# A change to a kernel

A Trainium2 kernel in raw Bass. Each change is traced through the code before it is run; then its result is given, and at the end why.

## The inputs

The reference program's inputs, by name, type and shape:

~~~text
L0_attn_x: float32 [4, 1024, 128]
L0_attn_conv_w: float32 [3, 128]
L0_attn_W_bc: float32 [128, 32]
L0_attn_b_bc: float32 [32]
L0_attn_W_dt: float32 [128, 8]
L0_attn_b_dt: float32 [8]
L0_attn_W_dtp: float32 [8, 128]
L0_attn_b_dtp: float32 [128]
L0_attn_A_log: float32 [128, 16]
L0_attn_Dcoeff: float32 [128]
L0_ffn_w_gate: float32 [352, 128]
L0_ffn_w_up: float32 [352, 128]
L0_ffn_w_down: float32 [128, 352]
~~~

## The kernel

This version passes the check below. Parts that the changes do not touch are left out, as marked.

~~~python
import concourse.bass as bass
from concourse import mybir
from contextlib import ExitStack
fp32 = mybir.dt.float32
bf16 = mybir.dt.bfloat16
u16 = mybir.dt.uint16
ALU = mybir.AluOpType
ACT = mybir.ActivationFunctionType
AX = mybir.AxisListType
BATCH, LENGTH, D = 4, 1024, 128
N = 16
RANK = 8
INNER = 352
UNIT = 512
UNITS = BATCH * LENGTH // UNIT
TILES = UNIT // 128
STATES = 4
E = 128 // STATES
QUADS = D // E
SETS = N // STATES
GROUPS = SETS * QUADS
# ... lines 22 to 24 left out
PAIRS = GROUPS // 2
SET_PAIRS = QUADS // 2
DECAYS = 3
def bank_of(unit, k):
    return 1 if unit == UNITS - 1 and k == GROUPS - 1 else (GROUPS * (unit - UNITS + 1) + k) % DECAYS
BANK_OF = [bank_of(i // GROUPS, i % GROUPS) for i in range(UNITS * GROUPS)]
BANK_FREE = [max([j + 1 for j in range(i) if BANK_OF[j] == BANK_OF[i]], default=0) for i in range(UNITS * GROUPS)]
DB = 2
# ... lines 33 to 43 left out
AT = {
    "pe x": 11, "pe conv": (13,), "pe z": 15, "pe B": (13, 1, 5, 10), "pe C": (5, 6, 8, 10),
    "pe sum": (8, 11, GROUPS, GROUPS), "pe r": 2, "pe xq": 12, "pe gate": (13, 13, 14, 14),
    "pe up": (15, 15, GROUPS, GROUPS), "pe hq": 4, "pe down": (7, 8), "act x": 12, "act window": 15,
    "act C": (4, 7, 9, 10), "act r": 0, "act r variance": 3, "act x1": 3, "act xq": 12, "act hq": 3,
    "act variance": 10, "act y": 11, "act x square": 7, "act h square": 7, "dve db": (15, 3, 7, 11), "dve dtx": 1,
    "dve tiles": (GROUPS, GROUPS, GROUPS + 1, GROUPS + 1),
    "dve x quant": {0: (4, False), 1: (5, True), 2: (5, False), 5: (9, False)},
    "dve h quant": {0: (1, False), 1: (4, False), 2: (5, True), 5: (8, False)}, "pool x norm": 3, "pool xq": 8,
    "pool h norm": 4, "pool h sum": 13, "pool h codes": 15, "pool hq": GROUPS,
# ... lines 54 to 60 stand in the diff
    return NEAR if f.first == UNITS - 2 else AT
def prep_places(u):
# ... lines 63 to 68 stand in the diff
def spread_out(t):
    return t.rearrange("p (b a) -> p b a", a=1).broadcast_to([t.shape[0], t.shape[1], BLOCK])
class Unit:
    def __init__(self, first):
        self.first = first
    def at(self, each, more=0):
        return self.first * each + more
    def nth(self, each, more=0):
        return self.first // 2 * each + more
    def beyond(self, n):
        return self.first >= n
def run(step, tail):
    for i in range(UNITS):
        step(*(Unit(i + n) if 0 <= i + n < UNITS else None for n in (2, 1, 0, -1, -2, -3)), i % 2)
    tail(*(Unit(UNITS - n) for n in (1, 2, 3)), (UNITS - 1) % 2)
def later(s, a, k, ahead, p):
    k += ahead
    unit, k, p = (s, k, p) if k < GROUPS else (a, k - GROUPS, 1 - p)
    return (unit, k, p) if unit is not None else None
class Order:
    def __init__(self, engine, semaphore, per_unit):
        self.engine, self.semaphore, self.per_unit = engine, semaphore, per_unit
    def unit(self, u):
        self.u, self.n = u, 0
    def mark(self, instruction):
        self.n += 1
# ... lines 95 to 100 stand in the diff
    x_tiles = x.rearrange("b (h q p) d -> (b h) p q d", p=128, q=TILES)
    out_tiles = out.rearrange("b (h q p) d -> (b h) p q d", p=128, q=TILES)
    x_rows = x.rearrange("b l d -> d (b l)")
    ctx = ExitStack()
    with ctx:
        ctx.enter_context(nc.allow_non_contiguous_dma(reason="small weights by column; one row of x per unit"))
        def sb(name, shape, dt=fp32):
            return ctx.enter_context(nc.sbuf_tensor(name, shape, dt))
        def pb(name, shape):
            return ctx.enter_context(nc.psum_tensor(name, shape, fp32))
        def sem(name):
            return ctx.enter_context(nc.semaphore(name))
# ... lines 113 to 115 left out
        wbc_rep = sb("wbc_rep", [128, 2, SETS, 128])
        bbc_rep = sb("bbc_rep", [128, 2, SETS])
# ... lines 118 to 121 left out
        alog = sb("alog", [128, QUADS, N])
        bbc = sb("bbc", [128, 2 * N])
        table_in = sb("table_in", [128, 2])
        aexp = sb("aexp", [128, QUADS, N])
        aneg = sb("aneg", [128, QUADS, SETS])
# ... lines 127 to 140 left out
        u_feat = [sb(f"u_feat{h}", [128, UNIT]) for h in range(2)]
        tanh_c = sb("tanh_c", [128, UNIT])
        half_taps = sb("half_taps", [128, 3])
        dtx = sb("dtx", [128, 2, UNIT])
        dt_rep = [sb(f"dt_rep{h}", [128, QUADS, 2, UNIT]) for h in range(2)]
        c_rep = [sb(f"c_rep{h}", [128, SETS, UNIT]) for h in range(2)]
        db = [sb(f"db{j}", [128, QUADS, UNIT]) for j in range(DB)]
        states = [sb("states0", [128, GROUPS, UNIT]), sb("states1", [128, ODD_STATES, UNIT])]
        product = sb("product", [128, PRODUCTS, 2, UNIT])
        conv_0 = product[:, 0, 0, :]
        wdt_t, wdtp = (states[1][0:RANK, 3, i * D:(i + 1) * D] for i in range(2))
        r_feat = sb("r_feat", [128, UNIT])
        norm_bufs = [(sb(f"var{n}", [128, TILES]), sb(f"var_eps{n}", [128, TILES]), sb(f"rstd{n}", [128, TILES]))
                     for n in range(2)]
        x1 = [sb(f"x1_{h}", [128, TILES, D]) for h in range(X1)]
        xq = sb("xq", [128, TILES, D])
        xq_t = sb("xq_t", [128, UNIT])
# ... lines 158 to 163 stand in the diff
            def __init__(self, blocks, rows):
                self.amax, self.scale, self.inv = blocks
                self.norm, self.magic, self.square = rows
        ROW = 8
        def quant_buffers(name, width):
            blocks = width // BLOCK
            lines = blocks // ROW + (blocks // ROW + 1) % 2
            return Quant([sb(f"{name}_amax", [128, lines, ROW + 1])] +
# ... lines 172 to 200 left out
        ps_f2 = pb("ps_f2", [128, 512])
# ... lines 202 to 207 left out
        near_up = (ps_f2, ps_decay[0], ps_decay[1], ps_f2)
        last_r, last_r_twin, last_x_norm, last_scale = ps_decay[0], ps_y, ps_b, ps_y[:, 0:TILES * D // BLOCK]
        last_gate = (ps_f1, ps_b, ps_y, ps_decay[0])
        last_up = (ps_f2, ps_decay[2], ps_f2, ps_decay[2])
        last_turn = (ps_decay[1], ps_decay[2], ps_decay[2], ps_decay[1])
        last_order = (0, 1, 3, 2)
        last_down = (ps_f1, ps_f2, ps_y, ps_decay[0])
        in_bank = (0, TILES - 1)
        last_q = [tail_quant(i, last_gate[i][:, 0:INNER] if i in in_bank else tail_norm[:, i]) for i in range(TILES)]
        last_states = [states[1][:], dt_rep[0][:].rearrange("p c i t -> p (c i) t"), c_rep[0][:]]
        def groups(s, k, n):
            if s.first < UNITS - 1:
                t = states[s.first % 2]
# ... lines 221 to 226 left out
        def gate_bank(f, i):
            return near_gate[i] if f.first == UNITS - 2 else (ps_f1, ps_f2)[i % 2]
        def up_bank(f, i):
            return near_up[i] if f.first == UNITS - 2 else (ps_f1, ps_f2)[i % 2]
        taps_in = sem("taps_in")
        z_in = sem("z_in")
        vec_in = sem("vec_in")
        alog_in = sem("alog_in")
        w_in = sem("w_in")
        masks = sem("masks")
        conv_order = sem("conv_order")
        tap_diag_done = sem("tap_diag_done")
        conv_done = sem("conv_done")
# ... lines 240 to 245 stand in the diff
        z_weights = sem("z_weights")
        z_ready = sem("z_ready")
        scan_ready = sem("scan_ready")
        setup_order = sem("setup_order")
        wq_ready = sem("wq_ready")
        wt_ready = sem("wt_ready")
        wt_taken = sem("wt_taken")
        x_in = [sem(f"x_in{h}") for h in range(2)]
# ... lines 254 to 261 left out
        dt_in = [sem(f"dt_in{c}") for c in range(QUADS)]
        b_mm = sem("b_mm")
        decay_done = sem("decay_done")
        db_done = sem("db_done")
        scan_done = sem("scan_done")
# ... lines 267 to 281 left out
        xq_evac = sem("xq_evac")
# ... lines 283 to 323 left out
        def _(sp):
            def load(a, o):
                unit = a.at(1)
                if a.beyond(2):
# ... lines 328 to 330 left out
            def load_halo(a, o):
                row = a.at(UNIT, -1 if o else UNIT)
                if a.beyond(2):
                    sp.wait_ge(sum_done, a.at(SETS, 1 - 2 * SETS))
                halo = x_feat[1][:, 0:1] if o else x_feat[0][:, UNIT + 1:UNIT + 2]
                sp.dma_start(halo, x_rows[:, bass.ds(row, 1)]).then_inc(halo_in[o], 16)
            load(Unit(0), 0)
            sp.dma_start(taps[:], conv_w.rearrange("k d -> d k")).then_inc(taps_in, 16)
            load_halo(Unit(0), 0)
# ... lines 340 to 357 left out
            load(Unit(1), 1)
            load_halo(Unit(1), 1)
            def replicate(a, o, quarters=range(QUADS)):
                sp.wait_ge(dt_out, a.at(1, 1))
                sp.wait_ge(dtx_done, a.at(1, 1))
                for c in quarters:
                    for n in range(STATES):
                        sp.dma_start(dt_rep[o][n * E:(n + 1) * E, c], dtx[c * E:(c + 1) * E]).then_inc(dt_in[c], 16)
# ... lines 366 to 379 left out
            replicate(Unit(0), 0, (0, 2, 3))
# ... lines 381 to 390 left out
            for o in range(2):
                sp.wait_ge(stored[o], 16 * (UNITS // 2 + o))
        @block.scalar
        def _(act):
            channels = a_log.rearrange("(c a e) k -> c a e k", c=QUADS, a=1)
            for c in range(QUADS):
                act.dma_start(alog[:, c, :], channels[c].broadcast_to([STATES, E, N])).then_inc(alog_in, 16)
# ... lines 398 to 403 left out
            def decay(s, k, p):
                m, c = k // QUADS, k % QUADS
                if m == 0:
                    act.wait_ge(dt_in[c], s.at(16 * STATES, 16 * STATES))
                i = s.at(GROUPS, k)
                if BANK_FREE[i]:
                    act.wait_ge(scan_done, BANK_FREE[i])
                nc.scalar.activation(ps_decay[BANK_OF[i]][:], dt_rep[p][:, c, 0, :], ACT.Exp,
                                     scale=aneg[:, c, m:m + 1]).then_inc(decay_done, 1)
            def head(a):
# ... lines 414 to 417 left out
                act.wait_ge(alog_in, 16 * QUADS)
# ... lines 419 to 421 left out
                for n in range(STATES):
                    rows = slice(n * E, (n + 1) * E)
                    nc.scalar.activation(aneg[rows], aexp[rows].rearrange("p c (m n) -> p n c m", n=STATES)[:, n],
# ... lines 425 to 428 left out
                nc.scalar.activation(dtx[:, 0, :], ps_prep[:], ACT.Softplus, bias=bz[:]).then_inc(dt_out, 1)
                act.wait_ge(dtx_done, 1)
                act.wait_ge(dt_out, 1)
                for n in range(STATES):
                    act.dma_start(dt_rep[0][n * E:(n + 1) * E, 1], dtx[E:2 * E]).then_inc(dt_in[1], 16)
# ... lines 434 to 436 left out
                act.wait_ge(scan_ready, 1 + STATES)
# ... lines 438 to 441 left out
            def c_of_first(m):
                act.wait_ge(head_c, m + 1)
                nc.scalar.activation(c_rep[0][:, m, :], ps_y[:], ACT.Identity,
                                     bias=bbc_rep[:, 1, m:m + 1]).then_inc(head_c_done, 1)
            def setup_weights(slot):
                if slot == 7:
                    act.wait_ge(wt_ready, 1)
                    nc.scalar.activation(gate_t[:], ps_f1[:, 0:INNER], ACT.Copy, scale=CODE_SCALE).then_inc(wt_taken, 1)
                    act.wait_ge(wt_ready, 2)
                    nc.scalar.activation(up_t[:], ps_f2[:, 0:INNER], ACT.Copy, scale=CODE_SCALE).then_inc(wt_taken, 1)
                if slot == 10:
                    act.wait_ge(wt_ready, 3)
                    for j, (_, rows) in enumerate(CHUNKS):
                        nc.scalar.activation(down_t[0:rows, j, :], ps_f1[0:rows, j * D:(j + 1) * D], ACT.Copy,
                                             scale=CODE_SCALE / HIDDEN_SCALE).then_inc(wt_taken, 1)
            def x_of(a, o):
                act.wait_ge(prep_mm, a.at(PREP_MM, 1))
                if a.beyond(2):
                    act.wait_ge(sum_done, a.at(SETS, 1 - 2 * SETS))
                nc.scalar.activation(x_feat[o][:, 1:UNIT + 1], ps_prep[:], ACT.Copy).then_inc(prep_evac, 1)
# ... lines 462 to 469 stand in the diff
                    act.wait_ge(dt_in[c], a.at(16 * STATES))
                act.wait_ge(prep_mm, a.at(PREP_MM, 3))
                nc.scalar.activation(dtx[:, 0, :], ps_prep[:], ACT.Softplus, bias=bz[:]).then_inc(dt_out, 1)
                nc.scalar.activation(ps_prep[:], ps_prep[:], ACT.Softplus, bias=bz[:]).then_inc(dt_done, 1)
            def c_of(a, o, m):
                act.wait_ge(prep_mm, a.at(PREP_MM, 4 + m))
                if m == 0 and a.beyond(2):
                    act.wait_ge(product_done, a.at(PAIRS, -PAIRS))
                nc.scalar.activation(c_rep[o][:, m, :], ps_prep[:], ACT.Identity,
                                     bias=bbc_rep[:, 1, m:m + 1]).then_inc(prep_evac, 1)
            def silu_of(f, i):
                act.wait_ge(gate_mm, f.at(2 + TILES, 3 + i))
                if i == 0 and f.beyond(1):
# ... lines 483 to 498 left out
            def variance(u, n, tile, out=None):
                if u.beyond(1):
# ... lines 501 to 505 left out
            def rstd_of(u, n):
                var, log_var, rstd = norm_bufs[n]
                act.wait_ge(var_done[n], u.at(1, 1))
                nc.scalar.activation(log_var[:], var[:], ACT.Ln, bias=eps[:, 0:1]).then_inc(ln_done[n], 1)
# ... lines 510 to 513 left out
            def gate(f, slot):
                if slot == AT["act r"]:
                    act.wait_ge(sum_done, f.at(SETS, SETS))
                    nc.scalar.activation(r_feat[:], ps_y[:], ACT.Copy).then_inc(res_done, 1)
                if slot == AT["act xq"]:
                    act.wait_ge(gate_mm, f.at(2 + TILES, 2))
                    nc.scalar.activation(xq_t[:], ps_f1[:], ACT.Copy).then_inc(xq_evac, 1)
                if f.first == UNITS - 2 and slot == NEAR["act tables"]:
                    tables(SILU)
                if f.first == UNITS - 2 and 0 <= slot - NEAR["act tiles"] < TILES:
                    silu_of(f, slot - NEAR["act tiles"])
            def x1_of(f):
                act.wait_ge(rstd_done[0], f.at(1, 1))
                if f.beyond(X1):
                    act.wait_ge(down_mm, f.at(4, 4 - 4 * X1))
                for i in range(TILES):
                    last = nc.scalar.activation(x1[f.first % X1][:, i, :], r_tile(i), ACT.Copy,
                                                scale=norm_bufs[0][2][:, i:i + 1])
                last.then_inc(x1_done, 1)
            def square_x(f, norm):
                act.wait_ge(x_norm_done, f.at(1, 1))
                if f.beyond(1):
# ... lines 536 to 541 left out
            def down(h, o, slot, bank, rstd_here=False, out=None):
                for j in range(len(CHUNKS)):
                    if slot == AT["act hq"] + j:
                        rows = CHUNKS[j][1]
                        act.wait_ge(down_mm, h.at(4, 1 + j))
                        nc.scalar.activation(hq_t[0:rows, j, :], bank[0:rows, :], ACT.Copy).then_inc(hq_evac, 1)
# ... lines 548 to 554 left out
            def normalised(h, o, tile, n=1, uses=0):
                act.wait_ge(rstd_done[n], h.at(1, 1 + uses))
                if h.beyond(2):
                    act.wait_ge(stored[o], h.nth(16))
                for i in range(TILES):
                    last = nc.scalar.activation(
                        y_out[o][:, i * D:(i + 1) * D], tile(i), ACT.Copy, scale=norm_bufs[n][2][:, i:i + 1])
                last.then_inc(y_done, 1)
            def step(b, a, s, f, g, h, p):
                first = not s.beyond(1)
                for k in range(GROUPS):
# ... lines 566 to 571 stand in the diff
                        if k == FIRST["act x"]:
                            x_of(a, 1 - p)
                        if k == FIRST["act window"]:
                            window(a, 1 - p, None)
                        setup_weights(k)
                    if f is not None:
                        gate(f, k)
                    if f is not None and k == AT["act r variance"]:
                        act.wait_ge(gate_mm, f.at(2 + TILES, 1))
# ... lines 581 to 586 left out
                    if h is not None:
                        down(h, 1 - p, k, ps_f2, True)
                    if a is not None:
                        for m, slot in enumerate(prep_places(a)["act C"]):
# ... lines 591 to 598 left out
            def tail(f, g, h, p):
# ... lines 600 to 623 left out
                def finish(n):
                    var, log_var, rstd = (t[:, 2 * n:2 * n + 2] for t in norm_bufs[0])
                    act.wait_ge(last_var, 2 * n + 2)
                    nc.scalar.activation(log_var, var, ACT.Ln, bias=eps[:, 0:1]).then_inc(last_ln, 1)
# ... lines 628 to 638 left out
                act.wait_ge(sum_done, f.at(SETS, SETS))
# ... lines 640 to 648 left out
                for i in range(TILES):
                    last = nc.scalar.activation(x1[f.first % X1][:, i, :], r_of_last(i), ACT.Copy,
# ... lines 651 to 654 left out
                nc.scalar.activation(xq_t[:], last_r[:], ACT.Copy).then_inc(xq_evac, 1)
# ... lines 656 to 680 left out
            head(Unit(0))
            run(step, tail)
        @block.gpsimd
        def _(pool):
# ... lines 685 to 691 left out
            order_x, order_h = Order(pool, x_code_order, POOL_CODES), Order(pool, h_code_order, POOL_CODES)
            def times_c(s, j, p):
                pool.wait_ge(scan_done, s.at(GROUPS, 2 * j + 2))
                if j % SET_PAIRS == 0 and not s.beyond(1):
                    pool.wait_ge(head_c_done, j // SET_PAIRS + 1)
                elif j == 0:
                    pool.wait_ge(prep_evac, s.at(PREP_EVAC, PREP_EVAC))
                if j % SET_PAIRS == 0 and (s.beyond(1) or j >= PRODUCTS):
# ... lines 700 to 705 stand in the diff
                nc.gpsimd.tensor_tensor(var_eps[:], var[:], eps[:], ALU.add).then_inc(norm_order, 1)
                pool.wait_ge(norm_order, 1)
                nc.gpsimd.tensor_tensor(rstd[:], var_eps[:], power[:], ALU.pow).then_inc(rstd_done[0], 1)
            def code_sum(order, u, b, width, magic_done):
                order.unit(u)
                pool.wait_ge(magic_done, u.at(1, 1))
                order.mark(nc.gpsimd.tensor_tensor(b.norm[:, 0:width], b.norm[:, 0:width], b.magic[:, 0:width], ALU.add))
            def code_sub(order, b, width):
# ... lines 714 to 716 left out
            def gate(f, slot):
                if slot == AT["pool x norm"]:
                    pool.wait_ge(x_inv_done, f.at(1, 1))
                    nc.gpsimd.tensor_tensor(blocked(qx.norm[:]), blocked(flat(x1[f.first % X1][:])),
                                            spread_out(qx.inv[:, 0:TILES * D // BLOCK]), ALU.mult).then_inc(x_norm_done, 1)
                if slot == AT["pool xq"]:
# ... lines 723 to 725 left out
                    if f.beyond(1):
                        pool.wait_ge(gate_mm, f.at(2 + TILES, 2 - 2 - TILES))
                    nc.gpsimd.tensor_tensor(blocked(flat(xq[:])), blocked(qx.magic[:, 0:TILES * D]),
                                            spread_out(qx.scale[:, 0:TILES * D // BLOCK]), ALU.mult).then_inc(xq_done, 1)
            def quant(g, slot):
                if slot == AT["pool h norm"]:
                    pool.wait_ge(h_inv_done, g.at(1, 1))
                    nc.gpsimd.tensor_tensor(blocked(qh.norm[:]), blocked(flat(hidden[:])),
                                            spread_out(qh.inv[:]), ALU.mult).then_inc(h_norm_done, 1)
                if slot == AT["pool h sum"]:
                    code_sum(order_h, g, qh, TILES * INNER, h_magic_done)
                if slot == AT["pool h codes"]:
                    code_sub(order_h, qh, TILES * INNER)
                if slot == AT["pool hq"]:
                    order_h.need()
                    if g.beyond(1):
                        pool.wait_ge(down_mm, g.at(4, -1))
                    nc.gpsimd.tensor_tensor(blocked(flat(hq[:])), blocked(qh.magic[:]),
# ... lines 744 to 749 stand in the diff
                        quant(g, k)
                    if a is None and k == GROUPS - 1 and AT["pool hq"] >= GROUPS:
                        quant(g, AT["pool hq"])
                    if h is not None:
                        quant(h, k + GROUPS)
                    if f is not None:
                        gate(f, k)
            def tail(f, g, h, p):
                def normalise(i):
                    pool.wait_ge(last_inv, i)
                    nc.gpsimd.tensor_tensor(blocked(last_q[i].norm), blocked(hidden[:, i, :]),
                                            spread_out(last_q[i].inv), ALU.mult).then_inc(last_norm, 1)
                def code(i):
                    q = last_q[i]
                    order_last.unit(Unit(i - 1))
# ... lines 765 to 769 left out
                    nc.gpsimd.tensor_tensor(blocked(tail_hq[:, i]), blocked(q.magic), spread_out(q.scale),
                                            ALU.mult).then_inc(last_hq, 1)
# ... lines 772 to 782 left out
            def head():
# ... lines 784 to 789 left out
                nc.gpsimd.tensor_tensor(blocked(wquant), blocked(norm), spread_out(qh.scale[:, 0:WCOLS // BLOCK]),
                                        ALU.mult).then_inc(wq_ready, 1)
# ... lines 792 to 794 left out
        def _(dve):
            setup = Order(dve, setup_order, 0)
            codes = Order(dve, code_order, 0)
            codes.unit(Unit(0))
            order_g = Order(dve, gate_order, DVE_GATE)
            order_q = Order(dve, quant_order, DVE_QUANT)
            setup.unit(Unit(0))
# ... lines 802 to 809 left out
            nc.vector.tensor_scalar(half_taps[:], taps[:], 0.5, None, ALU.mult).then_inc(conv_order, 1)
            nc.vector.tensor_scalar(center[:], ident[:], 1.0 / D, None, ALU.subtract)
            nc.vector.tensor_reduce(out=gather[:], in_=ident[:].rearrange("p (n e) -> p e n", n=STATES),
# ... lines 813 to 815 left out
            nc.vector.tensor_scalar(conv_0, x_feat[0][:, 1:UNIT + 1], half_taps[:, 1:2], None,
                                    ALU.mult).then_inc(conv_order, 1)
            dve.wait_ge(conv_order, 2)
            nc.vector.scalar_tensor_tensor(out=conv_0, in0=x_feat[0][:, 0:UNIT], scalar=half_taps[:, 0:1], in1=conv_0,
                                           op0=ALU.mult, op1=ALU.add).then_inc(conv_order, 1)
            dve.wait_ge(conv_order, 3)
            dve.wait_ge(halo_in[0], 16)
            nc.vector.scalar_tensor_tensor(out=conv_0, in0=x_feat[0][:, 2:UNIT + 2], scalar=half_taps[:, 2:3], in1=conv_0,
                                           op0=ALU.mult, op1=ALU.add).then_inc(conv_done, 1)
# ... lines 825 to 829 left out
            nc.vector.scalar_tensor_tensor(out=u_feat[0][:], in0=tanh_c[:], scalar=1.0, in1=conv_0,
                                           op0=ALU.add, op1=ALU.mult).then_inc(u_done, 1)
            dve.wait_ge(vec_in, 16 * 3)
            for n in range(STATES):
                rows = slice(n * E, (n + 1) * E)
                setup.mark(nc.vector.tensor_copy(bbc_rep[rows].rearrange("p k m -> p (k m)"),
                                                 bbc[rows].rearrange("p (q n) -> p n q", n=STATES)[:, n]))
            for i in range(2):
                nc.vector.tensor_copy(
                    wbc_rep[:, i].rearrange("p m (n e) -> p (m n) e", n=STATES),
# ... lines 840 to 842 left out
            nc.vector.tensor_scalar(skip_diag[:], ident[:], dskip1[:], None, ALU.mult).then_inc(selectors, 1)
# ... lines 844 to 847 left out
            def quant_op(n, src, dst, b, width, twice=1.0):
# ... lines 849 to 860 left out
                if n == 1 and wide:
                    return nc.vector.tensor_scalar(b.scale[:].rearrange("p (a r) -> p a r", r=ROW), b.amax[:, :, 0:ROW],
                                                   1.0 / (6.0 * TIE_DOWN), 1e-12 * twice, ALU.mult, ALU.max)
                if n == 1 and b.square is not None:
                    return nc.vector.tensor_scalar(b.scale.rearrange("p (a r) -> p a r", a=TAIL_ROWS), b.amax,
                                                   1.0 / (6.0 * TIE_DOWN), 1e-12 * twice, ALU.mult, ALU.max)
                if n == 1:
                    return nc.vector.tensor_scalar(b.scale[:, 0:blocks], amax[:, 0:blocks], 1.0 / (6.0 * TIE_DOWN),
                                                   1e-12 * twice, ALU.mult, ALU.max)
                if n == 2:
                    return nc.vector.reciprocal(b.inv[:, 0:blocks], b.scale[:, 0:blocks])
                if n == 3:
                    return nc.vector.tensor_tensor(blocked(norm), blocked(src), spread_out(b.inv[:, 0:blocks]),
                                                   ALU.mult)
# ... lines 875 to 877 left out
                if n == 5:
                    return nc.vector.tensor_scalar(magic, magic, 1.0, MAGIC, ALU.max, ALU.mult)
# ... lines 880 to 887 left out
                return nc.vector.tensor_tensor(blocked(dst), blocked(norm), spread_out(b.scale[:, 0:blocks]),
                                               ALU.mult)
            def head():
                dve.wait_ge(dt_out, 1)
                nc.vector.tensor_tensor(dtx[:, 1, :], dtx[:, 0, :], x_feat[0][:, 1:UNIT + 1], ALU.mult).then_inc(dtx_done, 1)
                for i in range(3):
                    last = nc.vector.tensor_scalar(tap_diag[:, i], ident[:], taps[:, i:i + 1], None, ALU.mult)
# ... lines 895 to 900 left out
                        setup.mark(last)
                    else:
                        last.then_inc(w_magic_done, 1)
            def half_times_b(part):
                cs = slice(2 * part, 2 * part + 2)
                dve.wait_ge(b_mm, 1)
                for c in range(QUADS)[cs]:
                    dve.wait_ge(dt_in[c], 16 * STATES)
                nc.vector.scalar_tensor_tensor(
# ... lines 910 to 916 stand in the diff
                if s.beyond(1) or m >= DB:
                    dve.wait_ge(scan_done, s.at(GROUPS, QUADS * (m - DB + 1)))
                nc.vector.scalar_tensor_tensor(
                    out=db[m % DB][:], in0=over(ps_b[:], QUADS), scalar=bbc_rep[:, 0, m:m + 1], in1=dt_rep[p][:, :, 1, :],
                    op0=ALU.add, op1=ALU.mult).then_inc(db_done, 1)
            def scan(s, k, p):
                ring = states[p].shape[1]
                if s.first == UNITS - 1 and k >= ring:
                    if k == ring + 2 * QUADS:
                        dve.wait_ge(product_done, s.at(PAIRS))
                elif p == 1 and k >= ring:
                    dve.wait_ge(product_done, s.at(PAIRS, (k - ring) // 2 + 1))
                elif s.beyond(2):
                    dve.wait_ge(product_done, s.at(PAIRS, (k - ring - GROUPS) // 2 + 1))
                dve.wait_ge(decay_done, s.at(GROUPS, k + 1))
# ... lines 932 to 938 stand in the diff
                    initial=states[0][:, k, UNIT - 1:UNIT] if p else 0.0,
                    op0=ALU.mult, op1=ALU.add).then_inc(scan_done, 1)
            def dtx_of(a, o):
                dve.wait_ge(dt_done, a.at(1))
                for c in range(QUADS):
                    dve.wait_ge(dt_in[c], a.at(16 * STATES))
                nc.vector.tensor_tensor(dtx[:, 1, :], ps_prep[:], x_feat[o][:, 1:UNIT + 1],
                                        ALU.mult).then_inc(dtx_done, 1)
            def gate(f, slot, early):
                src = flat(x1[f.first % X1][:])
                for n in [n for n, place in AT["dve x quant"].items() if place == (slot, early)]:
                    if n == 0:
                        order_g.unit(f)
                        dve.wait_ge(x1_done, f.at(1, 1))
                        if f.beyond(1):
                            dve.wait_ge(xq_done, f.at(1))
                    elif n == 5:
                        dve.wait_ge(x_square_done, f.at(1, 1))
                        if f.beyond(1):
# ... lines 958 to 963 left out
                    elif n == 5:
# ... lines 965 to 968 left out
                for i in [i for i, place in enumerate(places(f)["dve tiles"]) if place == slot and not early]:
                    dve.wait_ge(silu_done, f.at(TILES, i + 1))
                    dve.wait_ge(up_mm, f.at(TILES, i + 1))
                    nc.vector.tensor_tensor(hidden[:, i, :], hidden[:, i, :], up_bank(f, i)[:, 0:INNER],
                                            ALU.mult).then_inc(hidden_done, 1)
            def quant(g, slot, early):
                for n in [n for n, place in AT["dve h quant"].items() if place == (slot, early)]:
# ... lines 976 to 978 left out
                    elif n == 5:
# ... lines 980 to 982 left out
                    if n == 1 and g.beyond(1):
# ... lines 984 to 987 left out
                    elif n == 5:
# ... lines 989 to 992 left out
            def times_last_c(s, k):
                j = k // 2
                dve.wait_ge(scan_done, s.at(GROUPS, k + 1))
                dve.wait_ge(prep_evac, s.at(PREP_EVAC, PREP_EVAC))
                dve.wait_ge(sum_done, s.at(SETS, (j - PRODUCTS) // SET_PAIRS + 1))
                nc.vector.scalar_tensor_tensor(
                    out=product[:, j % PRODUCTS, k % 2, :], in0=ps_prep[:], scalar=bbc_rep[:, 1, SETS - 1:SETS],
                    in1=groups(s, k, 1)[:, 0, :],
                    op0=ALU.add, op1=ALU.mult).then_inc(last_product, 1)
            def step(b, a, s, f, g, h, p):
                first = not s.beyond(1)
                for k in range(GROUPS):
                    if k == 2 and first:
                        half_times_b(1)
                    if k == 4 and first:
                        times_b(s, 1, p)
# ... lines 1009 to 1015 stand in the diff
                    for early in (True, False):
                        if not early and s is not None:
                            scan(s, k, p)
                        if g is not None:
                            gate(g, k + GROUPS, early)
                            quant(g, k, early)
                        if f is not None:
                            gate(f, k, early)
                    if a is not None and k == prep_places(a)["dve dtx"]:
                        dtx_of(a, 1 - p)
            def tail(f, g, h, p):
# ... lines 1027 to 1042 left out
                def norm_of_x():
# ... lines 1044 to 1052 left out
                    nc.vector.tensor_tensor(blocked(last_x_norm[:]), blocked(last_r_twin[:]), spread_out(x_inv),
                                            ALU.mult).then_inc(x_norm_done, 1)
                    dve.wait_ge(x_norm_done, f.at(1, 1))
                    lines_of_x = D * TILES // BLOCK // ROW
                    codes.mark(nc.vector.tensor_scalar(
                        last_scale.rearrange("p (a r) -> p a r", r=ROW), qx.amax[:, 0:lines_of_x, 0:ROW],
                        1.0 / (6.0 * TIE_DOWN), 1e-12, ALU.mult, ALU.max))
                def codes_of_x():
# ... lines 1061 to 1065 left out
                    codes.mark(nc.vector.tensor_tensor(
# ... lines 1067 to 1069 left out
                        ALU.mult))
# ... lines 1071 to 1077 left out
                    nc.vector.tensor_tensor(blocked(flat(xq[:])), blocked(last_x_norm[:]), spread_out(x_scale),
                                            ALU.mult).then_inc(xq_done, 1)
                def held(i):
                    return last_q[i].norm if i in in_bank else hidden[:, i, :]
                def hidden_of_last(i):
                    dve.wait_ge(last_silu, i + 1)
                    dve.wait_ge(last_up_mm, i + 1)
                    nc.vector.tensor_tensor(held(i), hidden[:, i, :], last_up[i][:, 0:INNER],
                                            ALU.mult).then_inc(last_hidden, 1)
# ... lines 1087 to 1111 left out
                times_last_c(f, GROUPS - 1)
# ... lines 1113 to 1136 left out
        def _(pe):
            pe.wait_ge(masks, 2)
            def head(a):
# ... lines 1140 to 1149 left out
                nc.tensor.matmul(ps_prep[:], wz[:], u_feat[0][:], start=True, stop=True).then_inc(prep_mm, PREP_MM - 1)
                pe.wait_ge(selectors, 1)
                spread_b(a, 0, 0)
                for m in range(3):
                    c_of_first(m)
            def c_of_first(m):
                if m:
                    pe.wait_ge(head_c_done, m)
                nc.tensor.matmul(ps_y[:], wbc_rep[:, 1, m], u_feat[0][:], start=True, stop=True).then_inc(head_c, 1)
            def setup_weights(slot):
# ... lines 1160 to 1165 stand in the diff
                                                       wquant[0:rows, (i * 3 + j) * D:(i * 3 + j + 1) * D],
                                                       ident[0:rows, 0:rows])
                        last.then_inc(wt_ready, 1)
                if slot == 9:
                    pe.wait_ge(wt_taken, 1)
                    for j, (start, rows) in enumerate(CHUNKS):
                        last = nc.tensor.matmul(ps_f1[0:rows, j * D:(j + 1) * D],
                                                wquant[:, 6 * D + start:6 * D + start + rows], center[:],
                                                start=True, stop=True)
                    last.then_inc(wt_ready, 1)
            def sum_states(s, m, p):
                if m == 0 and s.beyond(1):
                    pe.wait_ge(res_done, s.at(1))
                elif m == 0:
                    pe.wait_ge(head_c_done, SETS)
                pe.wait_ge(product_done, s.at(PAIRS, (m + 1) * SET_PAIRS))
                if m == 0:
                    for c in range(QUADS):
                        nc.tensor.matmul(ps_y[c * E:(c + 1) * E, :], skip_diag[:, c * E:(c + 1) * E],
                                         x_feat[p][:, 1:UNIT + 1], start=True, stop=False)
                for c in range(QUADS):
                    last = nc.tensor.matmul(ps_y[c * E:(c + 1) * E, :], gather[:],
                                            product[:, (m * SET_PAIRS + c // 2) % PRODUCTS, c % 2, :],
                                            start=False, stop=(m == SETS - 1))
                last.then_inc(sum_done, 1)
            def prep(a, o, slot):
                at = prep_places(a)
                if slot == at["pe x"]:
                    pe.wait_ge(x_in[o], a.nth(16, 16))
                    pe.wait_ge(prep_evac, a.at(PREP_EVAC))
                    if not a.beyond(2):
# ... lines 1197 to 1210 left out
                        last.then_inc(prep_mm, 1)
                if slot == at["pe z"]:
                    pe.wait_ge(u_done, a.at(1, 1))
                    nc.tensor.matmul(ps_prep[:], wz[:], u_feat[o][:], start=True, stop=True).then_inc(prep_mm, 1)
            def c_of(a, o, m):
                if m == 0:
                    pe.wait_ge(dtx_done, a.at(1, 1))
                else:
                    pe.wait_ge(prep_evac, a.at(PREP_EVAC, 1 + m))
# ... lines 1220 to 1227 stand in the diff
                    if f.beyond(1):
                        pe.wait_ge(hidden_done, f.at(TILES, -1))
                    else:
                        pe.wait_ge(wt_taken, 5)
                    for i in range(TILES):
                        last = nc.tensor.matmul(ps_f1[:, i * D:(i + 1) * D], r_feat[:, i * 128:(i + 1) * 128],
                                                center[:], start=True, stop=True)
                    last.then_inc(gate_mm, 1)
                if f.first == UNITS - 2 and places(f)["pe xq"] - 4 <= slot < places(f)["pe xq"]:
# ... lines 1237 to 1244 left out
                if f.first == UNITS - 2:
# ... lines 1246 to 1253 left out
            def gate_of(f, i):
                if i == 0:
                    pe.wait_ge(xq_evac, f.at(1, 1))
                elif i > 1:
                    pe.wait_ge(silu_done, f.at(TILES, i - 1))
                elif f.beyond(2):
                    pe.wait_ge(y_done, f.at(1, -1))
                elif f.beyond(1):
                    pe.wait_ge(hidden_done, f.at(TILES))
                nc.tensor.matmul((ps_f1, ps_f2)[i % 2][:, 0:INNER], xq_t[:, i * 128:(i + 1) * 128], gate_t[:],
                                 start=True, stop=True).then_inc(gate_mm, 1)
            def up_of(f, i):
                pe.wait_ge(*((silu_done, f.at(TILES, 3 + i)) if i < 2 else (hidden_done, f.at(TILES, i - 1))))
                nc.tensor.matmul((ps_f1, ps_f2)[i % 2][:, 0:INNER], xq_t[:, i * 128:(i + 1) * 128], up_t[:],
                                 start=True, stop=True).then_inc(up_mm, 1)
            def unread(bank, n):
                for _ in range(n):
# ... lines 1271 to 1277 stand in the diff
                pe.wait_ge(*gate_free)
                nc.tensor.matmul(near_gate[i][:, 0:INNER], xq_t[:, i * 128:(i + 1) * 128], gate_t[:],
                                 start=True, stop=True).then_inc(gate_mm, 1)
            def near_up_of(f, i):
                before_last = UNITS * GROUPS - GROUPS
                up_free = ((y_done, f.at(1, -1)), (scan_done, before_last + 13), (scan_done, before_last + 16),
                           (hidden_done, f.at(TILES, 1)))[i]
                pe.wait_ge(*up_free)
                nc.tensor.matmul(near_up[i][:, 0:INNER], xq_t[:, i * 128:(i + 1) * 128], up_t[:],
# ... lines 1287 to 1293 left out
            def down(h, slot, bank, bank_free=None, turned=0):
                for j, (start, rows) in enumerate(CHUNKS):
                    if slot == AT["pe hq"] + j:
                        if j == 0:
                            pe.wait_ge(hq_done, h.at(1, 1))
                        elif j > turned:
# ... lines 1300 to 1306 left out
                if slot in AT["pe down"]:
# ... lines 1308 to 1311 left out
                    for i in range(n * each, (n + 1) * each):
                        last = project(bank, slice(i * D, (i + 1) * D), x1[h.first % X1][:, i, :],
                                       lambda j, rows: hq_t[0:rows, j, i * 128:(i + 1) * 128])
                    if i == TILES - 1:
                        last.then_inc(down_mm, 1)
            def step(b, a, s, f, g, h, p):
                first = not s.beyond(1)
                for k in range(GROUPS):
                    if g is not None:
                        gate(g, k + GROUPS)
                    if first and k == 1:
                        c_of_first(3)
                    if first and k == 2:
                        spread_b(s, 1, p)
                    for m, slot in enumerate(AT["pe B"]):
# ... lines 1327 to 1333 stand in the diff
                        if slot == GROUPS + k and f is not None and (m == SETS - 1 or f.first < UNITS - 1):
                            sum_states(f, m, 1 - p)
                    if first:
                        setup_weights(k)
                        prep(a, 1 - p, k)
                    if f is not None:
                        gate(f, k)
                    if h is not None:
                        down(h, k, ps_f2, (hidden_done, g.at(TILES, TILES)) if k == AT["pe hq"] else None)
                    if a is not None:
                        for m, slot in enumerate(prep_places(a)["pe C"]):
# ... lines 1345 to 1348 left out
                    if a is None and k == GROUPS - 1:
                        near_gate_of(f, 2)
                        near_gate_of(f, 3)
                        sum_states(s, SETS - 2, p)
            def tail(f, g, h, p):
                def sum_of_last():
                    m = SETS - 1
                    for c in range(QUADS):
# ... lines 1357 to 1361 left out
                def r_of_last():
                    pe.wait_ge(res_done, f.at(1, 1))
                    pe.wait_ge(hidden_done, g.at(TILES, 2))
                    for bank in (last_r_twin, last_r):
                        if bank is last_r:
                            down(h, AT["pe hq"], ps_prep, (last_product, QUADS))
# ... lines 1368 to 1377 left out
                def gate_of_last(i):
                    gate_free = ((silu_done, f.at(TILES)), (xq_done, f.at(1, 1)), (xq_done, f.at(1, 1)),
                                 (xq_evac, f.at(1, 1)))[i]
                    if i == 0:
                        pe.wait_ge(xq_evac, f.at(1, 1))
                    pe.wait_ge(*gate_free)
# ... lines 1384 to 1401 left out
                def project_tile(i):
# ... lines 1403 to 1405 left out
                    project(last_down[i], slice(0, D), x1[f.first % X1][:, i, :],
# ... lines 1407 to 1443 left out
            head(Unit(0))
# ... lines 1445 to 1462 left out
~~~

## The check

Each version is built for the chip and then run in the instruction-level simulator with its race detector on. The run must end, and the outputs must be finite and agree with the reference within bounds. A version can fail by a data race, a semaphore race, a deadlock, NaN or inf, wrong values, a read of memory that it has not written, or a refusal by the build. The simulator fills memory that was never written with NaN and refuses most reads of bytes that still belong to an earlier tile.

## Change 1, to the kernel above

~~~diff
--- before.py
+++ after.py
@@ -54,7 +54,7 @@
 }
 FIRST = {**AT,
     "pe x": 0, "pe conv": (1, 2), "pe z": 3, "pe C": (7, 9, 10, 11), "act x": 0, "act window": 4,
-    "act C": (7, 8, 9, 11), "dve dtx": 6,
+    "act C": (7, 8, 9, 11), "dve dtx": 8,
 }
 NEAR = {**AT, "pe xq": 12, "pe tiles": 13, "act tables": 14, "act tiles": 14, "dve tiles": (16, 17, 18, 19)}
 def places(f):
@@ -63,6 +63,8 @@
     return FIRST if u.first == 1 else AT
 DVE_GATE, DVE_QUANT = 2, 2
 POOL_CODES = 2
+POOL_SET, POOL_UNITS = 2, 2
+POOL_AT = {"pe": (3, 2), "act": (4, 2), "pool": (3, 3)}
 PREP_MM, PREP_EVAC = 3 + SETS, 1 + SETS
 def blocked(t):
     return t.rearrange("p (b k) -> p b k", k=BLOCK)
@@ -95,6 +97,8 @@
         return instruction.then_inc(self.semaphore, 1)
     def need(self, n=None):
         self.engine.wait_ge(self.semaphore, self.u.at(self.per_unit, self.n if n is None else n))
+def spreads(u, m):
+    return u.at(SETS, m + 1) - min(u.first, POOL_UNITS) - (u.first < POOL_UNITS and m >= POOL_SET)
 def over(t, n):
     return t.rearrange("p (a t) -> p a t", a=1).broadcast_to([t.shape[0], n, t.shape[1]])
 def build(nc, x, conv_w, w_bc, b_bc, w_dt, b_dt, w_dtp, b_dtp, a_log, dcoeff, w_gate, w_up, w_down, out):
@@ -158,6 +162,7 @@
         hidden = sb("hidden", [128, TILES, INNER])
         hq = sb("hq", [128, TILES, INNER])
         hq_t = sb("hq_t", [128, 3, UNIT])
+        pool_b = hq_t[:, 1, :]
         squares = [t.rearrange("p (q d) -> p q d", q=TILES) for t in (r_feat[:], hq_t[:, 0, :])]
         y_out = [sb(f"y_out{h}", [128, TILES * D]) for h in range(2)]
         class Quant:
@@ -240,6 +245,9 @@
         head_c = sem("head_c")
         head_c_done = sem("head_c_done")
         db_half = sem("db_half")
+        pool_b_mm = sem("pool_b_mm")
+        pool_b_done = sem("pool_b_done")
+        pool_db = sem("pool_db")
         w_magic_done = sem("w_magic_done")
         w_code_order = sem("w_code_order")
         selectors = sem("selectors")
@@ -462,8 +470,16 @@
             def u_of(a, o):
                 act.wait_ge(prep_mm, a.at(PREP_MM, 2))
                 if a.beyond(2):
-                    act.wait_ge(b_mm, a.at(SETS, -SETS))
+                    act.wait_ge(b_mm, spreads(Unit(a.first - 2), SETS - 1))
+                if POOL_UNITS >= a.first - 1 >= 1:
+                    act.wait_ge(pool_b_mm, a.first - 1)
                 nc.scalar.activation(u_feat[o][:], ps_prep[:], ACT.Silu).then_inc(u_done, 1)
+            def b_for_pool(s):
+                act.wait_ge(pool_b_mm, s.at(1, 1))
+                if s.beyond(1):
+                    act.wait_ge(pool_db, s.at(1))
+                nc.scalar.activation(pool_b, ps_f2[:], ACT.Identity,
+                                     bias=bbc_rep[:, 0, POOL_SET:POOL_SET + 1]).then_inc(pool_b_done, 1)
             def dt_of(a):
                 act.wait_ge(dtx_done, a.at(1))
                 for c in range(QUADS):
@@ -566,6 +582,8 @@
                     at = later(s, a, k, AHEAD, p)
                     if at:
                         decay(*at)
+                    if s.first < POOL_UNITS and k == POOL_AT["act"][s.first]:
+                        b_for_pool(s)
                     if first:
                         if k == 0:
                             c_of_first(3)
@@ -700,6 +718,13 @@
                     pool.wait_ge(sum_done, s.at(SETS, (j - PRODUCTS) // SET_PAIRS + 1))
                 nc.gpsimd.tensor_tensor(product[:, j % PRODUCTS], groups(s, 2 * j, 2),
                                         over(c_rep[p][:, j // SET_PAIRS, :], 2), ALU.mult).then_inc(product_done, 1)
+            def times_b(s, p):
+                for c in range(QUADS):
+                    pool.wait_ge(dt_in[c], s.at(16 * STATES, 16 * STATES))
+                pool.wait_ge(pool_b_done, s.at(1, 1))
+                pool.wait_ge(scan_done, s.at(GROUPS, QUADS * (POOL_SET - DB + 1)))
+                nc.gpsimd.tensor_tensor(db[POOL_SET % DB][:], over(pool_b, QUADS), dt_rep[p][:, :, 1, :],
+                                        ALU.mult).then_inc(pool_db, 1)
             def norm_of(f):
                 var, var_eps, rstd = norm_bufs[0]
                 pool.wait_ge(var_done[0], f.at(1, 1))
@@ -744,6 +769,8 @@
                                             spread_out(qh.scale[:]), ALU.mult).then_inc(hq_done, 1)
             def step(b, a, s, f, g, h, p):
                 for k in range(GROUPS):
+                    if s.first < POOL_UNITS and k == POOL_AT["pool"][s.first]:
+                        times_b(s, p)
                     if s is not None and k % 2 and (a is not None or k < GROUPS - QUADS):
                         times_c(s, k // 2, p)
                     if g is not None:
@@ -910,7 +937,7 @@
                     out=db[0][:, cs], in0=over(ps_b[:], 2), scalar=bbc_rep[:, 0, 0:1], in1=dt_rep[0][:, cs, 1, :],
                     op0=ALU.add, op1=ALU.mult).then_inc(db_done if part else db_half, 1)
             def times_b(s, m, p):
-                dve.wait_ge(b_mm, s.at(SETS, m + 1))
+                dve.wait_ge(b_mm, spreads(s, m))
                 if m == 0:
                     for c in range(QUADS):
                         dve.wait_ge(dt_in[c], s.at(16 * STATES, 16 * STATES))
@@ -932,7 +959,9 @@
                 if k < 2 and not s.beyond(1):
                     dve.wait_ge(db_half, 1)
                 else:
-                    dve.wait_ge(db_done, s.at(SETS, k // QUADS + 1))
+                    if k // QUADS >= POOL_SET and s.first < POOL_UNITS:
+                        dve.wait_ge(pool_db, s.at(1, 1))
+                    dve.wait_ge(db_done, spreads(s, k // QUADS))
                 nc.vector.tensor_tensor_scan(
                     out=groups(s, k, 1)[:, 0, :], data0=ps_decay[BANK_OF[s.at(GROUPS, k)]][:],
                     data1=db[k // QUADS % DB][:, k % QUADS, :],
@@ -1009,7 +1038,7 @@
                     for m, slot in enumerate(AT["dve db"]):
                         if k == slot and m == 0 and a is not None:
                             times_b(a, 0, 1 - p)
-                        if k == slot and m > (1 if first else 0):
+                        if k == slot and m > (1 if first else 0) and not (s.first < POOL_UNITS and m == POOL_SET):
                             times_b(s, m, p)
                     if a is None and k > GROUPS - QUADS:
                         times_last_c(s, k - 1)
@@ -1160,6 +1189,7 @@
                 if slot == 6:
                     pe.wait_ge(wq_ready, 1)
                     pe.wait_ge(z_ready, 2)
+                    pe.wait_ge(pool_b_done, 1)
                     for i, bank in enumerate((ps_f1, ps_f2)):
                         for j, (start, rows) in enumerate(CHUNKS):
                             last = nc.tensor.transpose(bank[:, start:start + rows],
@@ -1220,8 +1250,13 @@
                 nc.tensor.matmul(ps_prep[:], wbc_rep[:, 1, m], u_feat[o][:], start=True, stop=True).then_inc(prep_mm, 1)
             def spread_b(u, m, o):
                 if u.beyond(1) or m:
-                    pe.wait_ge(db_done, u.at(SETS, m))
+                    pe.wait_ge(db_done, spreads(u, m) - 1)
                 nc.tensor.matmul(ps_b[:], wbc_rep[:, 0, m], u_feat[o][:], start=True, stop=True).then_inc(b_mm, 1)
+            def b_for_pool(s, o):
+                if s.beyond(1):
+                    pe.wait_ge(wt_taken, 2)
+                nc.tensor.matmul(ps_f2[:], wbc_rep[:, 0, POOL_SET], u_feat[o][:],
+                                 start=True, stop=True).then_inc(pool_b_mm, 1)
             def gate(f, slot):
                 if slot == AT["pe r"]:
                     pe.wait_ge(res_done, f.at(1, 1))
@@ -1271,7 +1306,7 @@
                     nc.tensor.matmul(bank[:, 0:INNER], ident[:], gate_t[:], start=True, stop=True)
             def near_gate_of(f, i):
                 before_last = UNITS * GROUPS - GROUPS
-                gate_free = ((xq_evac, f.at(1, 1)), (db_done, UNITS * SETS), (scan_done, before_last + 15),
+                gate_free = ((xq_evac, f.at(1, 1)), (db_done, UNITS * SETS - POOL_UNITS), (scan_done, before_last + 15),
                              (silu_done, f.at(TILES, 1)))[i]
                 if i == 0:
                     pe.wait_ge(xq_evac, f.at(1, 1))
@@ -1327,7 +1362,12 @@
                         if slot == k and m == 0 and a is not None:
                             spread_b(a, m, 1 - p)
                         if slot == k and m > (1 if first else 0):
-                            spread_b(s, m, p)
+                            if s.first >= POOL_UNITS or m < POOL_SET:
+                                spread_b(s, m, p)
+                            elif m == POOL_SET:
+                                spread_b(s, m + 1, p)
+                    if s.first < POOL_UNITS and k == POOL_AT["pe"][s.first]:
+                        b_for_pool(s, p)
                     for m, slot in enumerate(AT["pe sum"]):
                         if slot == k:
                             sum_states(s, m, p)
~~~

### Trace

1. Inventory, in order.
 - `FIRST["dve dtx"]` moves from 6 to 8.
 - New constants are `POOL_SET=2`, `POOL_UNITS=2` and `POOL_AT`.
 - `spreads(u, m)` counts `b_mm` and `db_done`.
 - `pool_b` is a view of `hq_t[:, 1, :]`, [128,512].
 - Semaphores `pool_b_mm`, `pool_b_done` and `pool_db` are added.
 - ACT: `u_of` waits change; `b_for_pool` copies `ps_f2` to `pool_b` at k=4 or k=2.
 - Pool: `times_b` writes `db[0]` at k=3.
 - DVE: waits in `times_b` and `scan` change, and set 2 is skipped for units 0 and 1.
 - PE: slot 6 gains a wait; the `spread_b` wait changes; `b_for_pool` writes `ps_f2` at k=3 or k=2; set 3 is spread at slot 5; the `near_gate_of` count changes.

2. Constants: UNITS=8, GROUPS=16, SETS=4, QUADS=4, SET_PAIRS=2. `spreads` gives unit 0: 1,2,2,3. Unit 1: 4,5,5,6. Unit 2: 7,8,9,10. Unit 7 ends at 32-2=30. The `s.first` reads are safe, since `run` gives s = Unit(i) on every trip.

3. Do the real increments match? PE, unit 0: head m=0 makes `b_mm` 1, k=2 makes 2, and slot 5 calls `spread_b(s, 3)` and makes 3. At slot 10 m=3 meets neither branch, so nothing is issued. Unit 1's m=0 at slot 13 makes 4. DVE: `half_times_b(1)` makes `db_done` 1, m=1 at k=4 makes 2, m=2 at slot 7 is skipped, m=3 at slot 11 makes 3. Unit 1 gives 4, 5, 6 and unit 2 begins with 7. The counts agree, and `UNITS * SETS - POOL_UNITS` = 30 equals the final `db_done`.

4. Does the early set 3 spread overwrite `ps_b` before set 1 is consumed? It waits for `db_done` >= 3-1 = 2, the increment of set 1's product. Unit 1 set 0 waits for 3, after set 3. Set 3 on DVE waits for `b_mm` 3 and uses bias column 3, matching the matmul.

5. `db[0]` on Pool: unit 0 waits for `scan_done` >= 4*(2-2+1) = 4, so the four set 0 scans have finished reading. Unit 1 waits for 20. The scan of k=8 waits for `pool_db` 1 (unit 1: 2) before reading. The next writer of `db[0]`, `times_b(a, 0)`, waits for `scan_done` 16-4 = 12, which covers set 2's four scans. Both hazards on this buffer are ordered.

6. `pool_b` holds wbc set 2 times u plus `bbc_rep[:, 0, 2]`, and Pool multiplies it by `dt_rep[p][:, :, 1, :]`. That is algebraically the old (B + bias) * dtx. Shapes are [128,4,512] on both sides through `over`. Operands are SBUF fp32, so Pool touches no PSUM. ACT reads PSUM and writes SBUF, which is legal; the Trainium skill's GPSIMD page warns about reading partitions another core wrote, but this instruction stays in each core's own partitions and its input came from ACT under a semaphore.

7. Can `pool_b` be overwritten too early? ACT for unit 1 waits for `pool_db` >= 1. `hq_t` chunks are otherwise written by `down(h, ...)`, and h is None until trip 3; `squares` takes only slice 0. Before that `hq` path, Pool has executed both products, and `hq_done` follows them on Pool. Whether an unprinted setup line stages something in `hq_t` cannot be seen.

8. `ps_f2` in trip 0: PE writes at k=3 with no wait of its own. Slot 6 waits for `z_ready` 2 before using the same bank, so does a z evacuation still read it at k=3? PE k=1 waited for `head_c_done` 3, which ACT gives after the Softplus with `bias=bz[:]` and after wz had served its matmul. If `z_ready` marks those two results, they were finished. Slot 6 then waits for `pool_b_done` 1, so the transposes do not overwrite ACT's source. The exact head lines are left out.

9. `ps_f2` in trip 1: PE k=2 waits for `wt_taken` 2, the `up_t` copy out of it. The next writer is `gate_of(f, 1)` at slot 13, which has no wait for f=0 beyond i=0's `xq_evac` 1. ACT issues that copy at slot 12, after `b_for_pool` at k=2; moreover Pool's `xq_done` follows its wait for `pool_b_done` 2, and `xq_t` derives from `xq`. That closes the apparent gap.

10. `u_feat` reuse: Unit 2 waits for `b_mm` 3 and, since 2 >= 1 >= 1, `pool_b_mm` 1. Unit 3 waits for 6 and 2. Unit 4 has first-1 = 3, so only `b_mm` 10. Every reader of the old contents is included.

11. `dt_rep` has a new reader on Pool. `replicate(Unit(2), 0)` waits for `dtx_done` 3. DVE gives that in trip 1 at k=1, after the unit 0 scans, which waited for `pool_db` 1. Thus Pool's read is complete. Unit 3 repeats this with `dtx_done` 4 and `pool_db` 2.

12. Deadlock with dtx at 8, trip 0: PE k=7 `c_of` m=0 waits for `dtx_done` 2, and DVE issues dtx after scan 8. Scan 8 needs `pool_db` 1 and `decay_done` 9. Pool at k=3 needs `scan_done` 4 and ACT's k=4 copy, whose matmul PE issued at k=3 before `prep` z. ACT may stop at k=7 in `c_of` m=0 waiting for PE, but the decay call stands first in the iteration, so decay 8 is already issued for any AHEAD >= 1. AHEAD itself is unprinted; the name and three decay banks fit at least 1.

13. More of that path: PE k=6 needs ACT's k=4 only, and ACT k=7 needs `wt_ready` 1 from PE k=6. PE k=8 sums need `product_done` 2, supplied by Pool at k=1 and k=3 from scans 0 to 3. If PRODUCTS is small, Pool may wait on `sum_done` later, but `times_b` precedes `times_c(1)` at k=3, so scan 8 does not depend on it. PE k=9 needs `wt_taken` 1, which ACT gives before its `c_of`. No cycle appears.

14. Trip 1: Pool k=3 waits for ACT k=2. ACT k=3 needs `gate_mm` 1 from PE k=2 and its own norm work; Pool's x norm at 3 is not needed by it. Scans 0 to 3 need `db_done` 4 and their `decay_done` counts, and `states[1]` waits name Pool products only from k=ring. The wdt views index row 3, so ring > 3, and `scan_done` 20 is reachable.

15. Weighing: counts, buffers and bank reuse all close on printed lines, with residual doubt over head uses of `ps_f2` and `hq_t` and unprinted tail waits on `db_done` or `b_mm`. The riskiest new access is the Pool write to `db[0]`, closed by the `scan_done` wait and the `pool_db` wait in `scan`. The forecast is that the version passes.

Verdict before the run: it passes the check (chance of passing: 81 in 100).

### Result

The version passed the check.

## Why change 1 passed

A near version failed with a semaphore race:

~~~text
SemaphoreRace: Pool (I-1256) increments semaphore 141:db_done from 2 to 3 and is not ordered after DVE (I-1646)'s wait for it >= 2, which can be met by DVE (I-1643) (incremented it to 2) and also by this update: on hardware the wait may pass after either.
~~~

From that version to this one (the hunks that bear on the fault; 2 others are left out):

~~~diff
--- before.py
+++ after.py
@@ -248,4 +248,5 @@
         pool_b_mm = sem("pool_b_mm")
         pool_b_done = sem("pool_b_done")
+        pool_db = sem("pool_db")
         w_magic_done = sem("w_magic_done")
         w_code_order = sem("w_code_order")
@@ -477,5 +478,5 @@
                 act.wait_ge(pool_b_mm, s.at(1, 1))
                 if s.beyond(1):
-                    act.wait_ge(db_done, s.at(SETS, POOL_SET + 1 - SETS))
+                    act.wait_ge(pool_db, s.at(1))
                 nc.scalar.activation(pool_b, ps_f2[:], ACT.Identity,
                                      bias=bbc_rep[:, 0, POOL_SET:POOL_SET + 1]).then_inc(pool_b_done, 1)
@@ -724,5 +725,5 @@
                 pool.wait_ge(scan_done, s.at(GROUPS, QUADS * (POOL_SET - DB + 1)))
                 nc.gpsimd.tensor_tensor(db[POOL_SET % DB][:], over(pool_b, QUADS), dt_rep[p][:, :, 1, :],
-                                        ALU.mult).then_inc(db_done, 1)
+                                        ALU.mult).then_inc(pool_db, 1)
             def norm_of(f):
                 var, var_eps, rstd = norm_bufs[0]
@@ -959,5 +960,7 @@
                     dve.wait_ge(db_half, 1)
                 else:
-                    dve.wait_ge(db_done, s.at(SETS, k // QUADS + 1))
+                    if k // QUADS >= POOL_SET and s.first < POOL_UNITS:
+                        dve.wait_ge(pool_db, s.at(1, 1))
+                    dve.wait_ge(db_done, spreads(s, k // QUADS))
                 nc.vector.tensor_tensor_scan(
                     out=groups(s, k, 1)[:, 0, :], data0=ps_decay[BANK_OF[s.at(GROUPS, k)]][:],
@@ -1247,10 +1250,6 @@
                 nc.tensor.matmul(ps_prep[:], wbc_rep[:, 1, m], u_feat[o][:], start=True, stop=True).then_inc(prep_mm, 1)
             def spread_b(u, m, o):
-                if u.first < POOL_UNITS and m > POOL_SET:
-                    m_before = POOL_SET
-                else:
-                    m_before = m
                 if u.beyond(1) or m:
-                    pe.wait_ge(db_done, u.at(SETS, m_before))
+                    pe.wait_ge(db_done, spreads(u, m) - 1)
                 nc.tensor.matmul(ps_b[:], wbc_rep[:, 0, m], u_feat[o][:], start=True, stop=True).then_inc(b_mm, 1)
             def b_for_pool(s, o):
@@ -1308,5 +1307,5 @@
             def near_gate_of(f, i):
                 before_last = UNITS * GROUPS - GROUPS
-                gate_free = ((xq_evac, f.at(1, 1)), (db_done, UNITS * SETS), (scan_done, before_last + 15),
+                gate_free = ((xq_evac, f.at(1, 1)), (db_done, UNITS * SETS - POOL_UNITS), (scan_done, before_last + 15),
                              (silu_done, f.at(TILES, 1)))[i]
                 if i == 0:
~~~

The easiest place to break was the count that says which `db` buffer is ready, since Pool now fills set 2 while DVE fills the others. Pool's product ends in `.then_inc(pool_db, 1)`, so every increment of `db_done` comes from DVE, in its program order. `scan` waits on `pool_db` for sets 2 and 3 of units 0 and 1, and on `spreads(...)` for DVE's own products.

The near version ended the same Pool product in `.then_inc(db_done, 1)`. For unit 0 that product waits for `scan_done` 4, `dt_in` and `pool_b_done`, none of which follows DVE's set 1 product or the wait for it. DVE's wait for `db_done` >= 2 was meant for the set 1 product (1 to 2). Pool could raise the count before DVE's set 1 product did and so meet the wait in its place, which is what the message says of I-1256 and I-1646. The wait is likely that of the scan at k=4, which could then read `db[1]` too soon; that outcome was not run. The rule comes from the message: a wait must not be open to an increment from another engine that is ordered neither after the wait nor after the increments that the wait counted. With Pool's increments moved away, `spread_b` and `near_gate_of` also had to count DVE products only, the latter to 32-2=30.

On a chip. No chip run of this version is shown, and a pass in the simulator leaves that open.

The trace in hindsight. Step 3 decided it: `db_done` runs 1, 2, 3 and then 4, 5, 6, all from DVE, and step 5 orders Pool's buffer through `scan_done` 4 or 20 and `pool_db`. Step 13's "PE k=6 needs ACT's k=4 only" is too narrow, since slot 6 also waits for `wq_ready` 1, which Pool gives, and `z_ready` 2; the verdict does not change. The trace never says outright that a second incrementing engine could make `db_done` ambiguous, so the real risk is closed by its counts but not named. Step 7 (`hq_t` in setup), step 8 (any use of `ps_f2` in the head, and `z_ready`), step 12 (AHEAD, taken from a name) and the tail doubt of step 15 rested on unseen lines; the pass settles these for the checker only.

To carry over. When part of a counted sequence of products moves to another engine, check for each wait on the semaphore that every increment it does not count is ordered after the wait or after the increments it counts; if the new engine has its own semaphore, recount every wait on the old one.
